# A change to a kernel

A Trainium2 kernel in raw Bass. Each change is traced through the code before it is run; then its result is given, and at the end why.

## The inputs

From the reference program:

~~~python
kernel_name = 'mk_decoder_postln_d1_seqx_r8_197fe4'
~~~

The reference program's inputs, by name, type and shape:

~~~text
x: float32 [16, 56, 256]
ctx_1024: float32 [16, 1500, 128]
L0_attn_Wq: float32 [16, 256, 16]
L0_attn_bq: float32 [16, 16]
L0_attn_Wk: float32 [16, 256, 16]
L0_attn_bk: float32 [16, 16]
L0_attn_Wv: float32 [16, 256, 16]
L0_attn_bv: float32 [16, 16]
L0_attn_Wo: float32 [256, 256]
L0_attn_bo: float32 [256]
L0_xattn_Wq: float32 [256, 2048]
L0_xattn_Wk: float32 [128, 2048]
L0_xattn_Wv: float32 [128, 2048]
L0_xattn_Wo: float32 [2048, 256]
L0_xattn_gq: float32 [128]
L0_xattn_gk: float32 [128]
L0_ffn_proj1: float32 [1024, 256]
L0_ffn_proj1_bias: float32 [1024]
L0_ffn_proj2: float32 [256, 1024]
L0_ffn_proj2_bias: float32 [256]
L0_ffn_gate_w: float32 [256, 8]
~~~

## The kernel

This version passes the check below. Parts that the changes do not touch are left out, as marked.

~~~python
import concourse.bass as bass
from concourse import mybir
from contextlib import ExitStack
F32 = mybir.dt.float32
F32R = mybir.dt.float32r
ALU = mybir.AluOpType
ACT = mybir.ActivationFunctionType
AX = mybir.AxisListType
B, T, E = 16, 56, 256
C, SK = 128, 1500
NH, HD = 16, 16
XH, XD = 16, 128
FF = 1024
P = 128
TOK = B * T
NT = TOK // P
EC = E // P
KT = 12
KP = SK // KT
UH = 8
UW = UH * T
# ... lines 22 to 25 left out
def overlay(nc, name, shape, dt=F32):
    with nc.sbuf_tensor(name, shape, dt) as t:
        return t
def rsqrt_refine(dve, link, y, a, t, gain=1.0):
# ... lines 30 to 33 left out
def linker(dve, sem):
    n = [0]
    def link(ins):
        n[0] += 1
        ins.then_inc(sem, 1)
        dve.wait_ge(sem, n[0])
    return link
def self_attention(nc, a, ident, gains, x_nat, xT, x1T_hi, x1T_lo, qo, wk_parts, xq_lo, vo_stored):
    ctx = ExitStack()
    with ctx:
        def sb(name, shape, dt=F32):
            return ctx.enter_context(nc.sbuf_tensor(name, shape, dt))
        def sem(name):
            return ctx.enter_context(nc.semaphore(name))
        PAIRS = B // 2
        NP = 4
        wq = sb("sa_wq", [P, EC, E])
        wk = sb("sa_wk", [P, EC, E])
        wv = sb("sa_wv", [P, EC, E])
        wo = wk
        bias = sb("sa_bias", [P, 3, EC])
        bo = sb("sa_bo", [P, E])
# ... lines 56 to 59 left out
        vbd = sb("sa_vbd", [P, B, NH // 2, 2 * HD])
        probs = sb("sa_probs", [P, NP, NH, 64])
# ... lines 62 to 64 left out
        stat = sb("sa_stat", [P, NT, 6])
        mv = sb("sa_mv", [P, NT, 2])
        rmax = sb("sa_rmax", [P, NP, NH])
        rsum = sb("sa_rsum", [P, 2, NH])
        lna = sb("sa_lna", [P, NT])
        lnl = sb("sa_lnl", [P, NT])
        lny = sb("sa_lny", [P, NT])
        lnt = sb("sa_lnt", [P, NT])
        ps = ctx.enter_context(nc.psum_tensor("sa_ps", [P, 8, 512], F32))
        scratch = qo[:, :, :].rearrange("p h t -> p (h t)")
        xwvT = scratch[:, 0:XH * C].rearrange("p (h c) -> p h c", h=XH)
        xwo = scratch[:, XH * C:XH * (C + E)].rearrange("p (h e) -> p h e", h=XH)
        vo = scratch[:, XH * (C + E):XH * (C + 2 * E)]
        xwq = scratch[:, XH * (C + 2 * E):XH * (C + 2 * E) + EC * XH * XD]
        xq_hi = wk_parts[:, :, :].rearrange("p s n -> p (s n)")
        WQ_PART = EC * XH * XD // PAIRS
        q_loaded, v_loaded, bias_loaded, ident_loaded, x_loaded, o_loaded, xvo_loaded, xwq_loaded = (
# ... lines 82 to 88 stand in the diff
        qT_mm, kT_mm, v_mm, qT_ready, kT_ready, v_low, v_high = (
            sem("sa_qT_mm"), sem("sa_kT_mm"), sem("sa_v_mm"), sem("sa_qT_ready"), sem("sa_kT_ready"),
            sem("sa_v_low"), sem("sa_v_high"))
        s_mm, s_masked, max_ready, shifted, exped, sum_ready, normed = (
            sem("sa_s_mm"), sem("sa_s_masked"), sem("sa_max_ready"), sem("sa_shifted"), sem("sa_exped"),
            sem("sa_sum_ready"), sem("sa_normed"))
        pT_mm, pT_ready, y_mm, yT_ready = sem("sa_pT_mm"), sem("sa_pT_ready"), sem("sa_y_mm"), sem("sa_yT_ready")
# ... lines 96 to 101 left out
        GROUPS = (0, 4), (4, NT)
        block = ctx.enter_context(nc.Block())
        @block.sync
        def _(sp):
# ... lines 106 to 118 left out
            sp.wait_ge(vo_ready, XH // 4)
            half = XH * E // 2
            sp.dma_start(a.vo.rearrange("p h e -> p (h e)")[:, 0:half], vo[:, 0:half]).then_inc(vo_stored, 16)
            sp.wait_ge(vo_ready, XH // 2)
            sp.dma_start(a.vo.rearrange("p h e -> p (h e)")[:, half:], vo[:, half:]).then_inc(vo_stored, 16)
        @block.gpsimd
        def _(pool):
            pool.memset(qT[:, :, TOK:TOK + 8], 0.0).then_inc(cleared, 1)
            pool.memset(vbd[:, :, :, :], 0.0).then_inc(cleared, 1)
            pool.memset(probs[:, :, :, :], 0.0).then_inc(cleared, 1)
# ... lines 129 to 141 left out
            for p in range(PAIRS):
# ... lines 143 to 148 left out
                if p >= 5:
                    for n in ((0, 1, 2), (3, 4), (5, 6))[p - 5]:
                        pool.tensor_tensor(x_nat[:, n, :], x_nat[:, n, :], bo[:, :], ALU.add).then_inc(xb_ready, 1)
        @block.scalar
        def _(act):
# ... lines 154 to 176 left out
            def take_pT(p):
                act.wait_ge(pT_mm, p + 1)
                if p >= 2:
                    act.wait_ge(y_mm, p - 1)
                act.activation(pT[:, p % 2, :, :], ps[:, 0:2, :].rearrange("p k (g q) -> p (k g) q", q=P),
                               ACT.Copy).then_inc(pT_ready, 1)
            def take_y(p):
                act.wait_ge(y_mm, p + 1)
                for i in range(EC):
                    act.activation(yT[:, i, 2 * p * T:2 * (p + 1) * T], ps[:, 2 + p % 2, i * 128:i * 128 + 2 * T],
                                   ACT.Identity, bias=bias[:, 2, i:i + 1]).then_inc(yT_ready, 1)
            def take_vo(m):
                act.wait_ge(vo_mm, m + 1)
                act.activation(vo[:, m * 2 * E:(m + 1) * 2 * E], ps[:, 6 + m % 2, :], ACT.Copy).then_inc(vo_ready, 1)
            def table(g):
                tiles = slice(*GROUPS[g])
# ... lines 193 to 196 left out
            def x1T_high(n):
                act.wait_ge(x1T_mm, n + 1)
                act.activation(x1T_hi[:, :, n * P:(n + 1) * P],
                               ps[:, n % 4, 0:EC * P].rearrange("p (k t) -> p k t", k=EC),
# ... lines 201 to 206 left out
            for p in range(PAIRS):
# ... lines 208 to 212 left out
                part = slice(p * WQ_PART, (p + 1) * WQ_PART)
                act.activation(xq_hi[:, part], xwq[:, part], ACT.Copy).then_inc(xq_hi_ready, 1)
                for m in VO_BESIDE.get(p, ()):
# ... lines 216 to 228 stand in the diff
        @block.vector
        def _(dve):
            link = linker(dve, dve_chain)
            dve.memset(pT[:, 0, 0:4, :], 0.0).then_inc(warm_set, 1)
            dve.wait_ge(bias_loaded, 48)
            for m in range(4):
                i, n = divmod(m, 2)
                dve.wait_ge(kT_mm, m + 1)
                for par in range(2):
                    dve.tensor_scalar(kT2[:, i, par, n * UW:(n + 1) * UW], ps[:, 4 + m, 0:UW],
                                      bias[:, 1, i:i + 1], parity[:, par:par + 1],
                                      ALU.add, ALU.mult).then_inc(kT_ready, 1)
            def take_v(m):
                dve.wait_ge(v_mm, m + 1)
                dve.tensor_copy(vbd[64:64 + T, 4 * m:4 * m + 4, :, HD:2 * HD],
                                ps[64:64 + T, m, :].rearrange("p (b g d) -> p b g d", b=4, d=HD)
                                ).then_inc(v_high, 1)
            def head_rows(p):
# ... lines 247 to 251 left out
                for i in range(EC):
                    for o in range(2):
                        col = 2 * T * i + T * o
                        dve.scalar_tensor_tensor(
                            probs[:, p % NP, 8 * i + o:8 * i + 8:2, 0:T], ps[:, 4:8, col:col + T], HD ** -0.5,
                            causal[:, :].unsqueeze(1).broadcast_to([P, 4, T]), ALU.mult, ALU.add
                        ).then_inc(s_masked, 1)
                dve.wait_ge(s_masked, 4 * (p + 1))
                dve.tensor_reduce(rmax[:, p % NP, :], probs[:, p % NP, :, 0:T], AX.X, ALU.max).then_inc(max_ready, 1)
# ... lines 261 to 266 left out
            def stats(n):
                dve.wait_ge(o_mm, n + 1)
                dve.wait_ge(xb_ready, n + 1)
                link(dve.tensor_tensor(z[:, n, :], ps[:, 4 + n % 2, 0:E], z[:, n, :], ALU.add))
                link(dve.bn_stats(stat[:, n, :], z[:, n, :]))
                dve.bn_aggr(mv[:, n, :], stat[:, n, :]).then_inc(stat_ready, 1)
            def variances(g):
                tiles = slice(*GROUPS[g])
                dve.wait_ge(stat_ready, tiles.stop)
                dve.tensor_scalar(lna[:, tiles], mv[:, tiles, 1], LN_EPS, None, ALU.add).then_inc(ln_table, 1)
# ... lines 277 to 322 left out
        def _(pe):
# ... lines 324 to 327 left out
            for w, base, done in ((wq, 0, qT_mm), (wk, 4, kT_mm)):
                if w is wk:
                    pe.wait_ge(k_loaded, 16)
                for m in range(4):
# ... lines 332 to 335 left out
                    mm.then_inc(done, 1)
# ... lines 337 to 377 left out
            def weigh(p):
# ... lines 379 to 387 left out
                mm.then_inc(y_mm, 1)
# ... lines 389 to 399 left out
            def project_vo(m):
                if m == 0:
                    pe.wait_ge(xvo_loaded, 32)
                    pe.wait_ge(s_masked, 4 * PAIRS)
                if m >= 2:
                    pe.wait_ge(vo_ready, m - 1)
                for h in (2 * m, 2 * m + 1):
                    mm = pe.matmul(ps[:, 6 + m % 2, (h % 2) * E:(h % 2 + 1) * E], xwvT[:, h, :], xwo[:, h, :],
                                   start=True, stop=True)
                mm.then_inc(vo_mm, 1)
            def turn_x1(n):
                pe.wait_ge(x1_ready, n + 1)
                if n == 0:
                    pe.wait_ge(yT_ready, 2 * PAIRS)
                if n >= 4:
                    pe.wait_ge(lo_ready, n - 3)
                for k in range(EC):
                    mm = pe.transpose(ps[:, n % 4, k * P:(k + 1) * P], z[:, n, k * P:(k + 1) * P], ident[:, :])
                mm.then_inc(x1T_mm, 1)
# ... lines 419 to 422 left out
            for p in range(PAIRS):
# ... lines 424 to 429 left out
                    project_out(n)
                for m in VO_BESIDE.get(p, ()):
                    project_vo(m)
# ... lines 433 to 444 stand in the diff
def query_path(nc, a, ident, gains, x1T_hi, x1T_lo, qo, wk_parts, xq_lo, wk_in, ctxT_in, wk_loaded, ctxT_loaded,
               x_nat, vo_stored):
    ctx = ExitStack()
    with ctx:
        def sb(name, shape, dt=F32):
            return ctx.enter_context(nc.sbuf_tensor(name, shape, dt))
        def sem(name):
            return ctx.enter_context(nc.semaphore(name))
        QH = 4
        wq_hi = wk_parts
        wq_lo = xq_lo[:, :].rearrange("p (k n) -> p k n", k=EC)
        wkT = sb("xq_wkT", [P, XH, C])
# ... lines 457 to 464 left out
        ps = ctx.enter_context(nc.psum_tensor("xq_ps", [P, 8, 512], F32))
        wkT_loaded = [sem(f"xq_wkT_loaded{i}") for i in range(XH // QH)]
        x1_stored, gains_ready = sem("xq_x1_stored"), sem("xq_gains_ready")
        q_mm, squared, mean_ready, table_ready, qn_ready, dve_chain, act_chain = (
# ... lines 469 to 473 left out
        V = (XH // QH) * NT
        TURN_LAG, QP_LAG = 2, 3
        @block.sync
        def _(sp):
            for i in range(XH // QH):
                heads = slice(i * QH, (i + 1) * QH)
                sp.dma_start(wkT[:, heads, :], a.xk_wT.rearrange("(h d) c -> d h c", d=XD)[:, heads, :]
                             ).then_inc(wkT_loaded[i], 16)
            sp.dma_start(a.x1.rearrange("(n p) e -> p n e", p=P), x_nat[:, :, :]).then_inc(x1_stored, 16)
            sp.dma_start(wk_in, a.xk_w).then_inc(wk_loaded, 16)
            for b in range(2):
                sp.dma_start(ctxT_in[:, b, :, :].rearrange("c t p -> c (t p)"), a.ctxT[b]
                             ).then_inc(ctxT_loaded[b], 16)
# ... lines 487 to 525 left out
        def _(act):
            act.wait_ge(gains_ready, 1)
            for v in range(V + TURN_LAG):
                if v < V:
# ... lines 530 to 532 left out
                    act.activation(sq[:, v % 2, :], ps[:, v % 4, :], ACT.Square).then_inc(squared, 1)
# ... lines 534 to 546 left out
        def _(dve):
            link = linker(dve, dve_chain)
            dve.tensor_tensor(gqk[:, :], gains[:, 0:1], gains[:, 1:2], ALU.mult).then_inc(gains_ready, 1)
            for v in range(V + QP_LAG):
                i = v % 2
                if v < V:
                    dve.wait_ge(squared, v + 1)
# ... lines 554 to 556 left out
                if v >= QP_LAG:
# ... lines 558 to 562 left out
                    dve.tensor_copy(qo[:, QH * quarter:QH * (quarter + 1), n * P:(n + 1) * P],
                                    ps[:, 6 + w % 2, :].rearrange("p (g t) -> p g t", g=QH)).then_inc(qp_ready, 1)
# ... lines 565 to 572 left out
class Phase:
# ... lines 574 to 583 left out
    def within(self, first, last):
        return self.b is None or first <= self.b <= last
# ... lines 586 to 588 left out
def each_phase(eng, body, loop_end):
# ... lines 590 to 594 left out
    for b in range(loop_end, B + 1):
# ... lines 596 to 598 left out
        eng.wait_ge(s, value)
STEPS = 2 * KT
SHIFT_LAG = KT + 2
DEN_LAG = SHIFT_LAG + 1
# ... lines 603 to 608 stand in the diff
    if ph.b is not None:
        u = 2 * ph.b + h
        return KT * u + t + (u - 2 + (t > TD) if u >= 2 else 0)
    return ph.at(2 * (KT + 1), (KT + 1) * h + t - 2 + (t > TD))
def pos_d(ph, h):
    if ph.b is not None:
        u = 2 * ph.b + h
        return min(KT * u + TD + 1, STEPS * B) + u - 2
    return ph.at(2 * (KT + 1), (KT + 1) * h + TD - 1)
def bank_s(ph, j):
    h, t = divmod(j, KT)
# ... lines 620 to 622 left out
def closes(ph, j):
    return j % KT == TD and (ph.b is None or 2 <= 2 * ph.b + j // KT <= 2 * B + 1)
def lagged(ph, j, lag):
    y = j - lag
    return y if ph.b is None or 0 <= STEPS * ph.b + y < STEPS * B else None
def vector_shifts(ph, y):
# ... lines 629 to 634 stand in the diff
    if j % 4 or not ph.within(-1, 14):
        return None
    if j == 20:
        return (2, 0) if ph.within(-1, 13) else None
    return (1, j // 4 + 1)
def cross_attention(nc, a, qo, wk_parts, ctxT_in, probs, wk_in, wk_loaded, ctxT_loaded, vo, vo_loaded):
    ctx = ExitStack()
    with ctx:
        def sb(name, shape, dt=F32):
            return ctx.enter_context(nc.sbuf_tensor(name, shape, dt))
        def sem(name):
            return ctx.enter_context(nc.semaphore(name))
        wk_hi, wk_lo = wk_parts[:, 0, :], wk_parts[:, 1, :]
# ... lines 648 to 650 left out
        q_hi = sb("xa_q_hi", [P, 2, UH, T], F32R)
        q_lo = sb("xa_q_lo", [P, 2, UH, T], F32R)
        scores = sb("xa_scores", [P, STEPS, UH, T])
# ... lines 654 to 660 left out
        ss = sb("xa_ss", [KP, KT, XH])
        lg = sb("xa_lg", [KP, KT, XH])
        nt = sb("xa_nt", [KP, KT, XH])
        rk = sb("xa_rk", [KP, 2, KT, XH])
        ones = sb("xa_ones", [KP, P])
        spare = sb("xa_spare", [KP, 1])
        k_ps = ctx.enter_context(nc.psum_tensor("xa_k_ps", [P, 2, 2, 512], F32))
        s_ps = ctx.enter_context(nc.psum_tensor("xa_s_ps", [P, 2, 512], F32))
        o_ps = ctx.enter_context(nc.psum_tensor("xa_o_ps", [P, 2, 512], F32))
        def score_slot(j):
            return scores[0:KP, j % STEPS, :, :].rearrange("p h q -> p (h q)")
        def squares(ph, j):
            if ph.b == -1:
                return scores[0:KP, KT + 4 * (j % 2):KT + 4 * (j % 2) + 3, :, :].rearrange("p s h q -> p (s h q)")[:, 0:UH * XD]
# ... lines 675 to 680 left out
        k_done, squared, summed = sem("xa_k_done"), sem("xa_squared"), sem("xa_summed")
# ... lines 682 to 692 left out
        def add_den(eng, ph, y):
            hy = (y // KT) % 2
            wait(eng, exp_done, ph.at(STEPS, y + 1))
# ... lines 696 to 701 left out
            else:
                wait(eng, den_done, ph.at(STEPS, y))
# ... lines 704 to 706 left out
        def _(sp):
            def load_ctxT(ph):
                src = a.ctxT[ph.b] if ph.b is not None else a.ctxT[bass.ds(ph.at(1, 0), 1)].rearrange("o c k -> (o c) k")
                sp.dma_start(ctxT_in[:, ph.parity(), :, :].rearrange("c t p -> c (t p)"), src
                             ).then_inc(ctxT_loaded[ph.parity()], 16)
# ... lines 712 to 716 left out
            def body(ph):
                if ph.within(-1, 14):
                    wait(sp, pv_done, ph.at(STEPS, 0))
# ... lines 720 to 724 left out
                if ph.b == B - 1:
                    sp.wait_ge(k_done, STEPS * B)
                    sp.dma_start(vo[:, :, :], a.vo).then_inc(vo_loaded, 16)
            each_phase(sp, body, 12)
        @block.gpsimd
        def _(pool):
            pool.memset(ones[:, :], 1.0).then_inc(ones_set, 1)
            pool.wait_ge(ones_set, 1)
            def q_low(ph, h):
                pool.wait_ge(qhi_ready, ph.at(2, h + 1))
                pool.tensor_tensor(q_lo[:, h, :, :], qo[:, UH * h:UH * h + UH, ph.tokens()],
                                   q_hi[:, h, :, :].bitcast(F32), ALU.subtract).then_inc(qlo_ready, 1)
            def body(ph):
# ... lines 738 to 740 left out
                for j in range(STEPS):
                    h, t = divmod(j, KT)
                    y = lagged(ph, j, SHIFT_LAG)
                    if y is not None and not vector_shifts(ph, y):
                        if y % KT == 0:
                            pool.wait_ge(gmax_ready, ph.at(2, y // KT + 1))
                        if ph.b == B - 1:
                            pool.wait_ge(shift_done, ph.at(STEPS, y))
                        wait(pool, exp_done, ph.at(STEPS, y - 1))
# ... lines 750 to 754 left out
                    if ph.within(0, 15) and t == KT - 1:
                        wait(pool, max_done, ph.at(2 * (KT - 1), (KT - 1) * (h + 1)))
                        wait(pool, shift_done, ph.at(STEPS, KT * (h - 1)))
# ... lines 758 to 764 left out
        def _(act):
            def q_high(ph, h):
                act.activation(q_hi[:, h, :, :], qo[:, UH * h:UH * h + UH, ph.tokens()], ACT.Copy
                               ).then_inc(qhi_ready, 1)
            def split_high(ph, c):
                i = ph.parity()
                act.wait_ge(ctxT_loaded[i], 16 * (ph.b // 2 + 1) if ph.b is not None else
# ... lines 772 to 776 left out
            def body(ph):
                for j in range(STEPS):
                    h, t = divmod(j, KT)
                    if ph.within(-1, 14):
                        wait(act, k_done, ph.at(STEPS, STEPS + j + 1))
                        wait(act, summed, ph.at(STEPS, STEPS + j - 1))
                        k_cols = k_ps[0:KP, j % 2, :, :].rearrange("p k n -> p (k n)")
                        for g in range(vector_heads(ph), UH):
                            head = UH * (j % 2) + g
# ... lines 786 to 788 left out
                        act.activation(squares(ph, j), k_cols[:, 0:vector_heads(ph) * XD], ACT.Square
                                       ).then_inc(squared, 1)
# ... lines 791 to 801 left out
                    if y is not None:
                        wait(act, shift_done, ph.at(STEPS, y + 1))
                        wait(act, pv_done, ph.at(STEPS, y - NPR + 1))
                        wait(act, den_done, ph.at(STEPS, y - NPR + 1))
                        act.activation(probs[0:KP, y % NPR, :], shifted[:, y % 2, :], ACT.Exp).then_inc(exp_done, 1)
# ... lines 807 to 814 left out
                    if t == 4 and ph.within(0, 15) and not (ph.b == 15 and h == 1):
                        if h == 1:
                            act.wait_ge(s_done, pos_s(ph, KT - 1) + 1)
                        elif ph.b != 0:
                            act.wait_ge(s_done, pos_s(ph.shift(-1), STEPS - 1) + 1)
                        q_high(ph.shift(h), 1 - h)
            act.wait_ge(wk_loaded, 16)
            split_high(Phase(0), 0)
            for c in range(4):
                part = slice(c * 512, (c + 1) * 512)
                act.activation(wk_hi[:, part], wk_in[:, part], ACT.Copy).then_inc(wk_hi_ready, 1)
# ... lines 826 to 828 left out
        def _(dve):
# ... lines 830 to 834 left out
            def body(ph):
                for j in range(STEPS):
                    h, t = divmod(j, KT)
                    if ph.within(0, 15):
# ... lines 839 to 841 left out
                        wait(dve, shift_done, ph.at(STEPS, j - STEPS + 1))
                        dve.tensor_tensor(scores[0:KP, j, :, :],
                                          s_ps[0:KP, bank_s(ph, j), 0:UW].rearrange("p (g q) -> p g q", q=T),
                                          rk[:, ph.parity(), t, UH * h:UH * h + UH].unsqueeze(2)
                                          .broadcast_to([KP, UH, T]), ALU.mult).then_inc(s_taken, 1)
                    if (ph.within(-1, 14) and j >= 1) or (ph.within(0, 15) and j == 0):
                        i = (j - 1) % STEPS
                        of = ph if j >= 1 else ph.shift(-1)
                        dve.wait_ge(squared, ph.at(STEPS, STEPS + j))
# ... lines 851 to 863 left out
                    for step, ahead, g in ((13, 1, slice(0, 6)), (1, 0, slice(6, 12))):
# ... lines 865 to 867 left out
                        if j == step:
                            dve.wait_ge(summed, ph.at(STEPS, STEPS + KT if ahead else STEPS))
                            dve.tensor_scalar(ss[:, g, :], ss[:, g, :], 1.0 / XD, RMS_EPS, ALU.mult, ALU.add
                                              ).then_inc(mean_ready, 1)
                        if j == step + 1:
                            dve.wait_ge(table_ready, ph.at(2, n))
                            count = [0]
                            def link(ins):
                                count[0] += 1
                                ins.then_inc(newton, 1)
                                dve.wait_ge(newton, ph.at(6, 3 * (n - 1) + count[0]))
# ... lines 879 to 881 left out
                    if y is not None and vector_shifts(ph, y):
                        if y % KT == 0:
                            dve.wait_ge(gmax_ready, ph.at(2, y // KT + 1))
                        dve.wait_ge(shift_done, ph.at(STEPS, y))
                        dve.wait_ge(exp_done, ph.at(STEPS, y - 1))
# ... lines 887 to 891 left out
                    if closes(ph, j):
# ... lines 893 to 899 left out
                        dve.wait_ge(pv_done, ph.at(STEPS, KT * (h - 1)))
# ... lines 901 to 907 left out
            dve.wait_ge(wk_loaded, 16)
# ... lines 909 to 916 left out
        def _(pe):
# ... lines 918 to 927 left out
            def body(ph):
                for j in range(STEPS):
                    h, t = divmod(j, KT)
                    if ph.within(-1, 14):
# ... lines 932 to 934 left out
                        wait(pe, squared, ph.at(STEPS, STEPS + j - 1))
# ... lines 936 to 945 left out
                    if closes(ph, j):
                        pe.wait_ge(den_done, ph.at(STEPS, KT * (h - 1)))
# ... lines 948 to 953 left out
                    if y is not None:
                        ty, hy, of = y % KT, (y // KT) % 2, ph.shift(y // STEPS)
                        if ty == 0:
                            wait(pe, o_taken, ph.at(2, y // KT - 1))
                            if hy == 0:
                                pe.wait_ge(nat_loaded[of.parity()], 16 * (of.b // 2 + 1) if of.b is not None else
                                           of.pair * 16 + 16 * (of.i // 2 + 1))
# ... lines 961 to 966 stand in the diff
    ctx = ExitStack()
    with ctx:
        def sb(name, shape, dt=F32):
            return ctx.enter_context(nc.sbuf_tensor(name, shape, dt))
        def sem(name):
            return ctx.enter_context(nc.semaphore(name))
        FC = FF // P
        NHB = 4
        vo_hi = sb("om_vo_hi", [P, XH, E], F32R)
        q_hi = sb("om_q_hi", [P, 4, UH, P], F32R)
        q_lo = sb("om_q_lo", [P, 4, UH, P], F32R)
        w1_hi = sb("om_w1_hi", [P, EC, FF], F32R)
        w1 = overlay(nc, "om_w1", [P, EC, FF])
        w1_lo = sb("om_w1_lo", [P, EC, FF], F32R)
        w2_hi = sb("om_w2_hi", [P, FC, E], F32R)
        w2 = overlay(nc, "om_w2", [P, FC, E])
        w2_lo = sb("om_w2_lo", [P, FC, E], F32R)
        b1 = sb("om_b1", [P, FC])
        b2 = sb("om_b2", [P, E])
        ident = sb("om_ident", [P, P])
        x1 = sb("om_x1", [P, NT, E])
        z = sb("om_z", [P, NT, E])
        x2T_hi = sb("om_x2T_hi", [P, EC, TOK], F32R)
        x2T_lo = sb("om_x2T_lo", [P, EC, TOK], F32R)
        xb = sb("om_xb", [P, NT, E])
        h_in = sb("om_h", [P, NHB, UW])
        stat = sb("om_stat", [P, NT, 6])
        mv = sb("om_mv", [P, NT, 2])
        lna = sb("om_lna", [P, 2, NT])
        lnl = sb("om_lnl", [P, 2, NT])
        lny = sb("om_lny", [P, 2, NT])
        lnt = sb("om_lnt", [P, 2, NT])
        ps = ctx.enter_context(nc.psum_tensor("om_ps", [P, 8, 512], F32))
        x1_loaded, w_loaded, b_loaded = sem("om_x1_loaded"), sem("om_w_loaded"), sem("om_b_loaded")
# ... lines 1001 to 1004 left out
        z_mm, stat_ready, ln_a, ln_l, ln_y, x2_ready, xb_ready = (
            sem("om_z_mm"), sem("om_stat_ready"), sem("om_ln_a"),
            sem("om_ln_l"), sem("om_ln_y"), sem("om_x2_ready"), sem("om_xb_ready"))
        x2T_mm, x2T_hi_ready, x2T_lo_ready, h_mm, h_ready, h_hi_ready, h_lo_ready, y_mm, out_ready, stored, dve_chain = (
# ... lines 1009 to 1011 left out
        GROUPS = ((0, 4), (4, 7)), ((0, 4), (4, 6), (6, 7))
        TURN_BEFORE = 3
        HALF_TILES = (4, NT)
# ... lines 1015 to 1018 left out
        def _(sp):
            sp.dma_start(x1[:, :, :], a.x1.rearrange("(n p) e -> p n e", p=P)).then_inc(x1_loaded, 16)
            sp.dma_start(ident[:, :], a.ident).then_inc(x1_loaded, 16)
            sp.dma_start(w1[:, :, :], a.w1T.rearrange("(k p) f -> p k f", p=P)).then_inc(w_loaded, 16)
            sp.dma_start(w2[:, :, :], a.w2T.rearrange("(k p) e -> p k e", p=P)).then_inc(w_loaded, 16)
            sp.dma_start(b1[:, :], a.b1).then_inc(b_loaded, 16)
            sp.dma_start(b2[:, :], a.b2.partition_broadcast(P)).then_inc(b_loaded, 16)
            for n in range(NT):
                sp.wait_ge(out_ready, n + 1)
# ... lines 1028 to 1034 stand in the diff
                m, g = (2 * n + h // UH) % 4, slice(h % UH, h % UH + heads)
# ... lines 1036 to 1042 stand in the diff
                              vo_hi[:, 2 * c:2 * c + 2, :].bitcast(F32), ALU.subtract).then_inc(vo_lo_ready[c % 2], 1)
        @block.gpsimd
        def _(pool):
            for c in range(1, XH // 2, 2):
                vo_low(pool, c)
            for i, (w, hi, lo) in enumerate(((w1, w1_hi, w1_lo), (w2, w2_hi, w2_lo))):
                pool.wait_ge(w_hi_ready, i + 1)
                pool.tensor_tensor(lo[:, :, :], w[:, :, :], hi[:, :, :].bitcast(F32), ALU.subtract).then_inc(w_lo_ready, 1)
            pool.wait_ge(b_loaded, 32)
            for n in range(NT):
                pool.wait_ge(x2_ready, n + 1)
                pool.tensor_tensor(xb[:, n, :], z[:, n, :], b2[:, :], ALU.add).then_inc(xb_ready, 1)
        @block.scalar
# ... lines 1056 to 1065 stand in the diff
            def table(i, g, count):
                tiles = slice(*GROUPS[i][g])
                act.wait_ge(ln_a, count)
                act.activation(lnl[:, i, tiles], lna[:, i, tiles], ACT.Ln).then_inc(ln_l, 1)
                act.wait_ge(ln_l, count)
                act.activation(lny[:, i, tiles], lnl[:, i, tiles], ACT.Exp, scale=-0.5).then_inc(ln_y, 1)
            def x2T_high(n):
                act.wait_ge(x2T_mm, n + 1)
                act.activation(x2T_hi[:, :, n * P:(n + 1) * P],
# ... lines 1075 to 1087 stand in the diff
                x2T_high(n)
            table(0, 1, 2)
            act.wait_ge(b_loaded, 32)
            for m in range(2 * FC):
                n, f = divmod(m, FC)
                if m == TURN_BEFORE:
                    for tile in range(4, NT):
# ... lines 1095 to 1098 left out
                act.activation(h_in[:, m % NHB, :], ps[:, 2 + m % 4, 0:UW], ACT.Gelu,
# ... lines 1100 to 1103 left out
                if m == 0:
                    act.wait_ge(q_lo_ready, q_piece_count(NT - 1, XH - 1))
                act.activation(hT_hi[:, f, n * UW:(n + 1) * UW], h_in[:, m % NHB, :], ACT.Copy
# ... lines 1107 to 1111 left out
        def _(dve):
            link = linker(dve, dve_chain)
            def q_low(n):
# ... lines 1115 to 1124 stand in the diff
            def variances(i, g, count):
                tiles = slice(*GROUPS[i][g])
                dve.wait_ge(stat_ready, NT * i + tiles.stop)
                dve.tensor_scalar(lna[:, i, tiles], mv[:, tiles, 1], LN_EPS, None, ALU.add).then_inc(ln_a, 1)
            def normalise(i, g, count):
                tiles = slice(*GROUPS[i][g])
                dve.wait_ge(ln_a, count)
                dve.wait_ge(ln_y, count)
                link(rsqrt_refine(dve, link, lny[:, i, tiles], lna[:, i, tiles], lnt[:, i, tiles]))
                for n in range(*GROUPS[i][g]):
                    dve.tensor_scalar(z[:, n, :], z[:, n, :], mv[:, n, 0:1], lny[:, i, n:n + 1],
                                      ALU.subtract, ALU.mult).then_inc(out_ready if i else x2_ready, 1)
            def x2T_low(n):
                dve.wait_ge(x2T_hi_ready, n + 1)
# ... lines 1139 to 1152 stand in the diff
                    normalise(0, 0, 1)
                if n == 5:
                    for tile in range(0, 4):
                        x2T_low(tile)
            variances(0, 1, 2)
            normalise(0, 1, 2)
            for m in range(2 * FC):
                n, f = divmod(m, FC)
                if m == TURN_BEFORE:
                    for tile in range(4, NT):
                        x2T_low(tile)
                if m % 2:
                    dve.wait_ge(h_ready, m + 1)
                    link(dve.tensor_copy(hT_hi[:, f, n * UW:(n + 1) * UW], h_in[:, m % NHB, :]))
                else:
                    dve.wait_ge(h_hi_ready, m // 2 + 1)
                dve.tensor_tensor(hT_lo[:, f, n * UW:(n + 1) * UW], h_in[:, m % NHB, :],
# ... lines 1170 to 1176 stand in the diff
                        normalise(1, g, 3 + g)
        @block.tensor
        def _(pe):
            def three(out, l_hi, l_lo, r_hi, r_lo, first, last):
                pe.matmul(out, l_hi, r_hi, start=first, stop=False)
# ... lines 1182 to 1194 stand in the diff
                               vo_hi[:, h, :], vo_lo[:, h, :], h == 0, h == XH - 1)
                mm.then_inc(z_mm, 1)
            def turn(n):
                pe.wait_ge(x2_ready, n + 1)
                if n == 4:
                    pe.wait_ge(x2T_lo_ready, 2)
                for k in range(EC):
                    mm = pe.transpose(ps[:, turn_bank(n), k * P:(k + 1) * P], z[:, n, k * P:(k + 1) * P], ident[:, :])
                mm.then_inc(x2T_mm, 1)
            def up(n):
# ... lines 1205 to 1208 left out
                for f in range(FC):
                    m = n * FC + f
                    if m == TURN_BEFORE:
                        for tile in range(4, NT):
# ... lines 1213 to 1215 left out
                    for k in range(EC):
                        cols = slice(n * UW, (n + 1) * UW)
                        mm = three(ps[:, 2 + m % 4, 0:UW], w1_hi[:, k, f * P:(f + 1) * P],
# ... lines 1219 to 1225 stand in the diff
                turn(n)
            project_out(NT - 1)
            up(0)
            up(1)
            for n in range(NT):
                pe.wait_ge(h_lo_ready, FC if n < 3 else 2 * FC)
                if n >= 4:
                    pe.wait_ge(stat_ready, NT + n - 3)
                rows = slice(n * P, (n + 1) * P)
                for f in range(FC):
                    mm = three(ps[:, (6, 7, 0, 1)[n % 4], 0:E], hT_hi[:, f, rows], hT_lo[:, f, rows],
                               w2_hi[:, f, :], w2_lo[:, f, :], f == 0, f == FC - 1)
                mm.then_inc(y_mm, 1)
class Arrays:
    pass
def program(nc, a):
    with ExitStack() as outer:
        vo_loaded = outer.enter_context(nc.semaphore("vo_loaded"))
        with ExitStack() as ctx:
            qo = ctx.enter_context(nc.sbuf_tensor("qo", [P, XH, TOK], F32))
            vo = overlay(nc, "vo", [P, XH, E])
            wk_parts = ctx.enter_context(nc.sbuf_tensor("wk_parts", [P, 2, XH * XD], F32R))
            ctxT_in = ctx.enter_context(nc.sbuf_tensor("ctxT_in", [P, 2, KT, KP], F32))
            probs = ctx.enter_context(nc.sbuf_tensor("probs", [P, NPR, UW], F32))
            wk_in = probs[:, :, :].rearrange("p n q -> p (n q)")[:, 0:XH * XD]
            wk_loaded = ctx.enter_context(nc.semaphore("wk_loaded"))
            ctxT_loaded = [ctx.enter_context(nc.semaphore(f"ctxT_loaded{i}")) for i in range(2)]
            vo_stored = ctx.enter_context(nc.semaphore("vo_stored"))
            xT = overlay(nc, "xT", [P, EC, TOK])
            with nc.sbuf_tensor("x1T_lo", [P, EC, TOK], F32R) as x1T_lo, \
                    nc.sbuf_tensor("x1T_hi", [P, EC, TOK], F32R) as x1T_hi, \
                    nc.sbuf_tensor("xq_lo", [P, EC * XH * XD], F32R) as xq_lo, \
                    nc.sbuf_tensor("x_nat", [P, NT, E], F32) as x_nat, \
                    nc.sbuf_tensor("ident", [P, P], F32) as ident, nc.sbuf_tensor("gains", [P, 2], F32) as gains:
                self_attention(nc, a, ident, gains, x_nat, xT, x1T_hi, x1T_lo, qo, wk_parts, xq_lo, vo_stored)
                query_path(nc, a, ident, gains, x1T_hi, x1T_lo, qo, wk_parts, xq_lo, wk_in, ctxT_in, wk_loaded,
                           ctxT_loaded, x_nat, vo_stored)
            cross_attention(nc, a, qo, wk_parts, ctxT_in, probs, wk_in, wk_loaded, ctxT_loaded, vo, vo_loaded)
        hT_hi = outer.enter_context(nc.sbuf_tensor("hT_hi", [P, FF // P, TOK], F32R))
        hT_lo = outer.enter_context(nc.sbuf_tensor("hT_lo", [P, FF // P, TOK], F32R))
        vo_lo = outer.enter_context(nc.sbuf_tensor("vo_lo", [P, XH, E], F32R))
        output_and_mlp(nc, a, qo, hT_hi, hT_lo, vo, vo_lo, vo_loaded)
def kernel(**inputs):
    import numpy as np
    import concourse.bacc as bacc
    from concourse.bass_utils import run_bass_kernel_spmd
    g = {k: np.asarray(v) for k, v in inputs.items()}
    def heads_in(w):
        return w.transpose(1, 0, 2).reshape(E, NH * HD)
# ... lines 1275 to 1278 left out
    x = g["x"].reshape(TOK, E)
    ctx = g["ctx_1024"]
    host = {
# ... lines 1282 to 1284 left out
        "ctxT": ctx.reshape(B, KP, KT, C).transpose(0, 3, 2, 1).reshape(B, C, SK),
# ... lines 1286 to 1305 left out
    a.x1 = nc.dram_tensor("x1_scratch", (TOK, E), F32, kind="Internal").ap()
    a.vo = nc.dram_tensor("vo_scratch", (P, XH, E), F32, kind="Internal").ap()
# ... lines 1308 to 1310 left out
~~~

## The check

Each version is built for the chip and then run in the instruction-level simulator with its race detector on. The run must end, and the outputs must be finite and agree with the reference within bounds. A version can fail by a data race, a semaphore race, a deadlock, NaN or inf, wrong values, a read of memory that it has not written, or a refusal by the build. The simulator fills memory that was never written with NaN and refuses most reads of bytes that still belong to an earlier tile.

## Change 1, to the kernel above

~~~diff
--- before.py
+++ after.py
@@ -82,7 +82,7 @@
             sem("sa_q_loaded"), sem("sa_v_loaded"), sem("sa_bias_loaded"), sem("sa_ident_loaded"),
             sem("sa_x_loaded"), sem("sa_o_loaded"), sem("sa_xvo_loaded"), sem("sa_xwq_loaded"))
         WARM = 3
-        VO_BESIDE = {5: (0, 1), 6: (2, 3), 7: (4,)}
+        VO_BESIDE = {5: (0, 1), 6: (2, 3)}
         OUT_BESIDE = {6: (0, 1), 7: (2, 3)}
         warm_set, k_loaded = sem("sa_warm_set"), sem("sa_k_loaded")
         cleared, xb_ready = sem("sa_cleared"), sem("sa_xb_ready")
@@ -216,13 +216,14 @@
                     take_vo(m)
             table(0)
             take_y(PAIRS - 1)
+            take_vo(4)
             take_vo(5)
             x1T_high(0)
             x1T_high(1)
-            take_vo(6)
             table(1)
             x1T_high(2)
             x1T_high(3)
+            take_vo(6)
             take_vo(7)
             for n in range(*GROUPS[1]):
                 x1T_high(n)
@@ -433,12 +434,11 @@
             weigh(PAIRS - 1)
             for n in range(4, NT):
                 project_out(n)
+            project_vo(4)
             project_vo(5)
-            turn_x1(0)
-            turn_x1(1)
+            for n in range(*GROUPS[0]):
+                turn_x1(n)
             project_vo(6)
-            turn_x1(2)
-            turn_x1(3)
             project_vo(7)
             for n in range(*GROUPS[1]):
                 turn_x1(n)
@@ -603,6 +603,7 @@
 PV_LAG = SHIFT_LAG + 3
 TD = 5
 NPR = 6
+EARLY = 2
 WH = 6
 def pos_s(ph, j):
     h, t = divmod(j, KT)
@@ -629,6 +630,16 @@
     return ph.b is not None and (ph.b == B - 1 and y % 4 != 3 or ph.b == B)
 def vector_adds(ph, y):
     return ph.b is not None and ph.b == B and y % 2 == 1
+def early_products(ph, j):
+    if ph.b == B - 1 and j >= 4:
+        first, last = j - 4, j - 3
+    elif ph.b == B and j % 2 == 0 and j <= 16:
+        first, last = STEPS - 4 + j // 2, STEPS - 3 + j // 2
+    elif ph.b == B and j == 17:
+        first, last = STEPS + 5, EARLY * XH
+    else:
+        return []
+    return [divmod(i, XH) for i in range(first, last)]
 def vector_heads(ph):
     return UH if ph.b == -1 else WH
 def split_at(ph, j):
@@ -961,6 +972,12 @@
                         wait(pe, exp_done, ph.at(STEPS, y + 1))
                         pe.matmul(o_ps[:, hy, 0:UW], ctx_nat[:, of.parity(), ty, :], probs[0:KP, y % NPR, :],
                                   start=(ty == 0), stop=(ty == KT - 1)).then_inc(pv_done, 1)
+                    for n, head in early_products(ph, j):
+                        if n == 0 and head == 0:
+                            pe.wait_ge(vo_loaded, 16)
+                            pe.wait_ge(squared, STEPS * B)
+                        pe.matmul(k_ps[:, 0, n, 0:E], qo[:, head, n * P:(n + 1) * P], vo[:, head, :],
+                                  start=(head == 0), stop=(head == XH - 1))
             pe.wait_ge(ones_set, 1)
             each_phase(pe, body, 14)
 def output_and_mlp(nc, a, qo, hT_hi, hT_lo, vo, vo_lo, vo_loaded):
@@ -1028,7 +1045,7 @@
                 sp.dma_start(a.out[n * P:(n + 1) * P, :], z[:, n, :]).then_inc(stored, 16)
             sp.wait_ge(stored, 16 * NT)
         def q_pieces(n):
-            heads = UH if n else UH // 2
+            heads = UH if n > EARLY else UH // 2
             out = []
             for piece in range(XH // heads):
                 h = piece * heads
@@ -1036,7 +1053,7 @@
                 out.append((q_hi[:, m, g, :], q_lo[:, m, g, :], qo[:, h:h + heads, n * P:(n + 1) * P], piece))
             return out
         def q_piece_count(n, h):
-            return 2 * n + 3 + h // UH if n else h // (UH // 2) + 1
+            return 2 * (n - EARLY) + 3 + h // UH if n > EARLY else h // (UH // 2) + 1
         def vo_low(eng, c):
             eng.wait_ge(vo_hi_ready, c + 1)
             eng.tensor_tensor(vo_lo[:, 2 * c:2 * c + 2, :], vo[:, 2 * c:2 * c + 2, :],
@@ -1056,10 +1073,10 @@
         def _(act):
             def q_high(n):
                 for hi, _, src, piece in q_pieces(n):
-                    if n >= 2:
-                        act.wait_ge(z_mm, n - 1)
+                    if n >= EARLY + 2:
+                        act.wait_ge(z_mm, n - EARLY - 1)
                     act.activation(hi, src, ACT.Copy).then_inc(q_hi_ready, 1)
-                    if n == 0:
+                    if n == EARLY:
                         for c in (2 * piece, 2 * piece + 1):
                             act.activation(vo_hi[:, 2 * c:2 * c + 2, :], vo[:, 2 * c:2 * c + 2, :],
                                            ACT.Copy).then_inc(vo_hi_ready, 1)
@@ -1075,13 +1092,11 @@
                                ps[:, turn_bank(n), 0:EC * P].rearrange("p (k t) -> p k t", k=EC),
                                ACT.Copy).then_inc(x2T_hi_ready, 1)
             act.wait_ge(vo_loaded, 16)
-            q_high(0)
-            q_high(1)
-            for n in range(2, NT):
+            for n in range(EARLY, NT):
                 q_high(n)
-                if n in (3, 4):
+                if n in (EARLY + 2, EARLY + 3):
                     act.wait_ge(w_loaded, 32)
-                    w, hi = ((w1, w1_hi), (w2, w2_hi))[n - 3]
+                    w, hi = ((w1, w1_hi), (w2, w2_hi))[n - EARLY - 2]
                     act.activation(hi[:, :, :], w[:, :, :], ACT.Copy).then_inc(w_hi_ready, 1)
             table(0, 0, 1)
             for n in range(0, 4):
@@ -1115,10 +1130,11 @@
                 for hi, lo, src, piece in q_pieces(n):
                     dve.wait_ge(q_hi_ready, q_piece_count(n, 0) + piece)
                     dve.tensor_tensor(lo, src, hi.bitcast(F32), ALU.subtract).then_inc(q_lo_ready, 1)
-                    if n == 0:
+                    if n == EARLY:
                         vo_low(dve, 2 * piece)
-            def stats(i, n, bank, done, other):
-                dve.wait_ge(done, n + 1)
+            def stats(i, n, bank, done, count, other):
+                if count > 0:
+                    dve.wait_ge(done, count)
                 link(dve.tensor_tensor(z[:, n, :], ps[:, bank, 0:E], other[:, n, :], ALU.add))
                 link(dve.bn_stats(stat[:, n, :], z[:, n, :]))
                 dve.bn_aggr(mv[:, n, :], stat[:, n, :]).then_inc(stat_ready, 1)
@@ -1139,14 +1155,15 @@
                 dve.tensor_tensor(x2T_lo[:, :, n * P:(n + 1) * P],
                                   ps[:, turn_bank(n), 0:EC * P].rearrange("p (k t) -> p k t", k=EC),
                                   x2T_hi[:, :, n * P:(n + 1) * P].bitcast(F32), ALU.subtract).then_inc(x2T_lo_ready, 1)
-            q_low(0)
-            q_low(1)
-            for n in range(NT):
+            q_low(EARLY)
+            q_low(EARLY + 1)
+            dve.wait_ge(x1_loaded, 32)
+            for n in range(EARLY):
+                stats(0, n, n, z_mm, 0, x1)
+            for n in range(EARLY, NT):
                 if n + 2 < NT:
                     q_low(n + 2)
-                if n == 0:
-                    dve.wait_ge(x1_loaded, 32)
-                stats(0, n, 4 + n % 4, z_mm, x1)
+                stats(0, n, 4 + n % 4, z_mm, n - EARLY + 1, x1)
                 if n == 3:
                     variances(0, 0, 1)
                 if n == 4:
@@ -1170,7 +1187,7 @@
                                   hT_hi[:, f, n * UW:(n + 1) * UW].bitcast(F32), ALU.subtract).then_inc(h_lo_ready, 1)
             for n in range(NT):
                 dve.wait_ge(xb_ready, n + 1)
-                stats(1, n, (6, 7, 0, 1)[n % 4], y_mm, xb)
+                stats(1, n, (6, 7, 0, 1)[n % 4], y_mm, n + 1, xb)
                 for g in range(3):
                     if n == GROUPS[1][g][1] - 1:
                         variances(1, g, 3 + g)
@@ -1182,13 +1199,13 @@
                 pe.matmul(out, l_hi, r_lo, start=False, stop=False)
                 return pe.matmul(out, l_lo, r_hi, start=False, stop=last)
             def project_out(n):
-                if n >= 4:
+                if n >= EARLY + 4:
                     pe.wait_ge(stat_ready, n - 3)
                 for h in range(XH):
                     if h % (UH // 2) == 0:
                         pe.wait_ge(q_hi_ready, q_piece_count(n, h))
                         pe.wait_ge(q_lo_ready, q_piece_count(n, h))
-                    if n == 0:
+                    if n == EARLY:
                         pe.wait_ge(vo_lo_ready[(h // 2) % 2], h // 4 + 1)
                     m = (2 * n + h // UH) % 4
                     mm = three(ps[:, 4 + n % 4, 0:E], q_hi[:, m, h % UH, :], q_lo[:, m, h % UH, :],
@@ -1219,7 +1236,7 @@
                                    w1_lo[:, k, f * P:(f + 1) * P], x2T_hi[:, k, cols], x2T_lo[:, k, cols],
                                    k == 0, k == EC - 1)
                     mm.then_inc(h_mm, 1)
-            for n in range(NT - 1):
+            for n in range(EARLY, NT - 1):
                 project_out(n)
             pe.wait_ge(x1_loaded, 32)
             for n in range(4):
~~~

### Trace

1. The diff, hunk by hunk.
- `VO_BESIDE` loses `7: (4,)`: projection 4 of `project_vo`/`take_vo` leaves the pair loop.
- ACT tail: `take_vo(4)` added before `take_vo(5)`; `take_vo(6)` moves behind `x1T_high(3)`. Semaphores `vo_ready`, `vo_mm`, `x1T_mm`.
- PE tail: `project_vo(4)` added, turns 0..3 made contiguous, `project_vo(6)` after them. Banks 0..3, 6, 7.
- `EARLY = 2` and `early_products(ph, j)`: a schedule of 32 matmuls.
- PE in `cross_attention`: matmuls of `qo` by `vo` into `k_ps[:, 0, n, 0:E]`, waits on `vo_loaded` and `squared`.
- `output_and_mlp`: `q_pieces`, `q_piece_count`, `q_high`, `q_low`, `stats`, `project_out` start at tile 2; tiles 0 and 1 are read by DVE from `ps` banks 0 and 1 with count 0.

2. Self-attention tail: can the new order deadlock? PE: `project_out(4..6)`, vo 4, vo 5, turns 0..3, vo 6, vo 7, turns 4..6. ACT: `table(0)`, `take_y(7)`, vo 4, vo 5, x1T 0, 1, `table(1)`, x1T 2, 3, vo 6, vo 7, x1T 4..6. Vo 4 waits `vo_ready` 3 and vo 5 waits 4, both met by takes 0..3 in pairs 5 and 6. Turns 0..3 need `x1_ready` and `yT_ready` 16, the latter from `take_y(7)`, already ahead on ACT. Vo 6 waits `vo_ready` 5 and vo 7 waits 6, met by takes 4 and 5. Take 6 waits `vo_mm` 7, which PE reaches after turn 3, and turn 3 has no wait on ACT's x1T (`n >= 4` only). Turn 4 waits `lo_ready` 1. `table(1)` needs the statistics of tiles 4..6, whose products precede vo 4. DVE lines 277-322 are left out, but the ACT order of x1T and tables among themselves is unchanged. No cycle is found.

3. Banks there: vo 4 uses bank 6, vo 5 bank 7. Vo 4 follows take 2 (`vo_ready` 3), the last reader of bank 6. SP stores the first half at `vo_ready` 4, takes 0..3, and the second at 8. The order of takes is still 0..7, so each count still names the same slice.

4. Does `early_products` cover each product once? b = 15: j = 4 gives index 0, j = 23 gives 19. b = 16: j = 0 gives first = 24-4 = 20; j = 2 gives 21; j = 16 gives 28; j = 17 gives 29, 30, 31. All 32 indices, `divmod(i, 16)` gives n = 0 heads 0..15, then n = 1. In the rolled loop `ph.b` is None, and neither comparison holds, so `[]`. `each_phase` unrolls `range(loop_end, B + 1)`, which includes 15 and 16.

5. Operands: both are F32 in SBUF, stationary `qo[:, head, n*P:(n+1)*P]` is 128 x 128, moving `vo[:, head, :]` is 128 x 256, output 256 fp32 in one bank. That is `qo.T @ vo`, the same product that `project_out` forms by hi and lo parts. Legal for TensorE.

6. Who writes `vo` before this read? `vo` is an overlay of 16 x 256 x 4 = 16384 bytes, and `wk_parts` is 2 x 2048 x 4 = 16384, taken next at the same place. SP loads `vo` after `k_done` 384, when all key products are complete. PE waits `vo_loaded` 16 at index 0. Could this hang? The load needs `k_done` 384, made by PE in phases up to 14, before phase 15 j = 4. SP's phase 14 wait `pv_done` 336 is batch 13's last product, which PE issues at phase 14 j = 16. SP lines 720-724 are left out; nothing printed makes SP's phase 15 depend on PE beyond that. Closed.

7. Is `qo` final for tiles 0 and 1? They hold tokens 0..255, batches 0..4. PE at phase 14 j = 17 waited `o_taken` 2*14 - 1 = 27, so batches 0..12 have been taken. The line that writes the result into `qo` is left out, but `o_taken` is the semaphore for it by name. No later phase writes those tokens.

8. `k_ps` bank use: ACT squares read `k_ps` and the last one of step j increments `squared`. Totals: phases -1..14, 24 each, 384 = `STEPS * B`, which PE waits for. PE writes `k_ps` only under `ph.within(-1, 14)` as far as printed. Scores go to `s_ps` and PV to `o_ps`, other banks, so the `first_mm` bit clearing, which the Trainium skill's PSUM page confines to one bank and its quadrants, does not touch open groups. Group n = 0 ends before n = 1 begins, in another bank.

9. Do the sums reach DVE? `k_ps` (4 banks), `s_ps` (2) and `o_ps` (2) fill the eight in that order, so `k_ps[:, 0, n]` is bank n. `om_ps` spans all eight, and `stats(0, n, n, z_mm, 0, x1)` reads `ps[:, n, 0:E]`, the same bank. Suspicion: the final matmul carries no `then_inc` and DVE waits on nothing from PE. The blocks are separate, and existing handovers rely on the block's end: `query_path` ends with DVE writing `qo`, which ACT's `q_high` reads in the next block with no printed wait. The block's end therefore has to join completed work. The PSUM page says an increment on a trailing nop is not completion while a drain is; which one the end of a block emits is not printed.

10. Second suspicion: bytes written as `xa_k_ps` are read as `om_ps`. Memory here is raw static tensors, with `vo` and `wk_parts` aliased and alternately written. The bytes were written, so no NaN fill remains; an ownership refusal would need tile releases, which this raw code does not print. It remains a residual risk.

11. Are banks 0 and 1 kept until read? PE begins the last block with `project_out(2..5)` into banks 6, 7, 4, 5. `turn(n)` waits `x2_ready`, which follows `normalise` and so all of `stats` 0..3, whose PSUM read is waited through `link`. Tile 6 reuses bank 6 and waits `stat_ready` 3, statistics of tile 2. Right.

12. Counts: pieces for n = 2 are 1..4; n = 3 gives 5, 6; n = 6, h = 15 gives 2*4+3+1 = 12 = 4 + 4*2. Slots `(2n + h//8) % 4`: tile 2 in 0, 1; tile 3 in 2, 3; tile 4 in 0, 1 after `z_mm` 1; tile 6 after `z_mm` 3, tile 4. `stats` waits `z_mm` n - 1: tile 2 at 1, tile 6 at 5. The weights index n - 4 is 0, 1. `vo_hi` pieces still run c = 0..7 under `n == EARLY`.

13. Deadlock in that block: DVE does `q_low(2)`, `q_low(3)`, stats 0, 1, then `q_low(4)`, which needs ACT after `z_mm` 1; PE's tile 2 needs only `q_low(2)` and `vo_lo`. At n = 4 `q_low(6)` needs `z_mm` 3, tile 4, whose low parts came at n = 2. `variances(0, 0, 1)` waits `stat_ready` 4 after stats 0..3. At n = 5 `x2T_low` needs the turns, which follow tiles 2..5. Closed.

14. The forecast is a pass. The riskiest access is DVE's unwaited read of banks 0 and 1, closed by the block boundary that `query_path`'s last writes of `qo` already depend on; the race or ownership refusal there ranks as the possible failure.

Verdict before the run: it passes the check (chance of passing: 72 in 100).

### Result

The version read memory that it had not written, or went out of bounds.

~~~text
RuntimeError: Attempt to read data for psum tensor om_ps (id: 6) accessed memory that's potentially conflicting with
  - xa_k_ps (line 678, 
~~~

## Trying a fix

Step 10 already named this as the residual risk. The message has `om_ps` as the tensor read and `xa_k_ps` as the conflicting owner: `stats(0, n, n, z_mm, 0, x1)` reads `ps` banks 0 and 1, which `early_products` filled through `k_ps`. The message is cut after "line 678". A repair must read through the writing handle, as `vo` does.

~~~diff
--- before.py
+++ after.py
@@ -981,5 +981,6 @@
             pe.wait_ge(ones_set, 1)
             each_phase(pe, body, 14)
-def output_and_mlp(nc, a, qo, hT_hi, hT_lo, vo, vo_lo, vo_loaded):
+    return k_ps
+def output_and_mlp(nc, a, qo, hT_hi, hT_lo, vo, vo_lo, vo_loaded, k_ps):
     ctx = ExitStack()
     with ctx:
@@ -1136,5 +1137,6 @@
                 if count > 0:
                     dve.wait_ge(done, count)
-                link(dve.tensor_tensor(z[:, n, :], ps[:, bank, 0:E], other[:, n, :], ALU.add))
+                src = ps[:, bank, 0:E] if count > 0 else k_ps[:, 0, n, 0:E]
+                link(dve.tensor_tensor(z[:, n, :], src, other[:, n, :], ALU.add))
                 link(dve.bn_stats(stat[:, n, :], z[:, n, :]))
                 dve.bn_aggr(mv[:, n, :], stat[:, n, :]).then_inc(stat_ready, 1)
@@ -1278,9 +1280,9 @@
                 query_path(nc, a, ident, gains, x1T_hi, x1T_lo, qo, wk_parts, xq_lo, wk_in, ctxT_in, wk_loaded,
                            ctxT_loaded, x_nat, vo_stored)
-            cross_attention(nc, a, qo, wk_parts, ctxT_in, probs, wk_in, wk_loaded, ctxT_loaded, vo, vo_loaded)
+            k_ps = cross_attention(nc, a, qo, wk_parts, ctxT_in, probs, wk_in, wk_loaded, ctxT_loaded, vo, vo_loaded)
         hT_hi = outer.enter_context(nc.sbuf_tensor("hT_hi", [P, FF // P, TOK], F32R))
         hT_lo = outer.enter_context(nc.sbuf_tensor("hT_lo", [P, FF // P, TOK], F32R))
         vo_lo = outer.enter_context(nc.sbuf_tensor("vo_lo", [P, XH, E], F32R))
-        output_and_mlp(nc, a, qo, hT_hi, hT_lo, vo, vo_lo, vo_loaded)
+        output_and_mlp(nc, a, qo, hT_hi, hT_lo, vo, vo_lo, vo_loaded, k_ps)
 def kernel(**inputs):
     import numpy as np
~~~

DVE now reads tiles 0 and 1 through `xa_k_ps`, the tensor that PE wrote, while `om_ps` still takes banks 0 and 1 only after `x2_ready`. The handle outlives its allocation exactly as `overlay` handles do, and no space or count changes. The first fault may hide a race on the last early matmul, which has no increment and rests on the block's end. That risk is moderate, so a pass is likelier than not. Chance of passing: 80 in 100.

The patched version passed the check.

The pass confirms that reading tiles 0 and 1 through the writing handle satisfies the check; the patched version was not run on a chip. The patch only quiets the check: the same matmuls, banks and order remain, and nothing of the change is given up. "exactly as `overlay` handles do" is too strong: `overlay` closes the allocation before any use, whereas `k_ps` is written while it is open.

## Why change 1 failed

The check's own text refuses a read of bytes that still belong to an earlier tile, and banks 0 and 1 still belonged to `xa_k_ps`, since nothing had written them through `om_ps` when `stats` read them. Before the change, `project_out` wrote and `stats` read tiles 0 and 1 through one `ps`, in one block. On a chip the sums should be intact (not run), provided that the block's end waits for the last early matmul, which the printed lines do not show: the Trainium skill's PSUM page says that nothing resets PSUM data within a process.

The trace in hindsight. Step 10 went wrong. It raised exactly this suspicion, then set it aside because the kernel is raw and prints no tile releases. It took ownership to need a release, though the check's text already named the refusal.

Its precedent fails too. `vo` and `wk_parts` share bytes, but `vo` is filled by `sp.dma_start(vo[:, :, :], a.vo)` and read as `vo`. The printed code passes one handle across functions, as with `vo`, `x_nat` and `qo`.

Step 14 then ranked the unwaited DVE read as the riskiest and closed it with the block boundary, which answers order but not ownership. Step 9's doubt about order was not what failed: the patched version still reads `k_ps[:, 0, n, 0:E]` in `stats` with no wait on a PE semaphore, and it passed.

The recounted semaphore values, slots and bank numbers in steps 2 to 8 and 11 to 13 hold.

To carry over. When a change hands data from one allocation to a later one over the same bytes, check that the reader uses the same tensor handle as the last writer. Matching bank numbers or addresses under another name do not satisfy this simulator for most reads.
